# A change to a kernel

A Trainium2 kernel in Tile for eight cores. Each change is traced through the code before it is run; then its result is given, and at the end why.

## The inputs

From the reference program:

~~~python
kernel_name = 'mk_cond_seq_d2_seqx_r8_b96f96'
~~~

The reference program's inputs, by name, type and shape, before any split over the cores:

~~~text
x: bfloat16 [2, 512, 144]
cond_1152: bfloat16 [2, 144]
L0_cond_ln1_w: bfloat16 [144]
L0_cond_ln1_b: bfloat16 [144]
L0_cond_wq: bfloat16 [144, 144]
L0_cond_wk: bfloat16 [144, 144]
L0_cond_wv: bfloat16 [144, 144]
L0_cond_wo: bfloat16 [144, 144]
L0_cond_wo_b: bfloat16 [144]
L0_cond_ln2_w: bfloat16 [144]
L0_cond_ln2_b: bfloat16 [144]
L0_cond_fc1_w: bfloat16 [144, 576]
L0_cond_fc1_b: bfloat16 [576]
L0_cond_fc2_w: bfloat16 [576, 144]
L0_cond_fc2_b: bfloat16 [144]
L0_cond_ada_w: bfloat16 [144, 864]
L0_cond_ada_b: bfloat16 [864]
L1_cond_w_adaln: bfloat16 [144, 864]
L1_cond_b_adaln: bfloat16 [864]
L1_cond_w_qkv: bfloat16 [144, 432]
L1_cond_b_qkv: bfloat16 [432]
L1_cond_w_proj: bfloat16 [144, 144]
L1_cond_b_proj: bfloat16 [144]
L1_cond_w_gate: bfloat16 [144, 4]
L1_cond_w1: bfloat16 [4, 144, 576]
L1_cond_b1: bfloat16 [4, 576]
L1_cond_w2: bfloat16 [4, 576, 144]
L1_cond_b2: bfloat16 [4, 144]
~~~

## The kernel

This version passes the check below.

~~~python
from concourse import mybir, bass
BF = mybir.dt.bfloat16
FP = mybir.dt.float16
F32 = mybir.dt.float32
I32 = mybir.dt.int32
ACT = mybir.ActivationFunctionType
OP = mybir.AluOpType
AX = mybir.AxisListType
ENG = mybir.EngineType
D = 144
H = 16
HD = 9
HID = 576
C2 = 72
NE = 4
LNEXP = "natural_log_exp_and_others"
PAIRS = [(g, hf) for g in range(4) for hf in range(2)]
NSUBS = (32, 16)
NSUB = NSUBS[0]
SHIFT = 60.0
ONE2 = 0.007826805114746094
RS_LIMIT = 1.0e30
W_NORM, W_TR, W_EV, W_GL, W_LN3 = 2, 1, 2, 0, 6
W_IF = (3, 3)
W_LN = (0, 0)
def input_shard_spec():
    return {
        "x": ("core_a", None, None),
        "cond_1152": ("core_a", None),
    }
def kernel(tc, ins, outs):
    with (
        tc.tile_pool(name="cst", bufs=1) as cst,
        tc.tile_pool(name="wrk", bufs=2) as wrk,
        tc.tile_pool(name="pbuf", bufs=8) as pbuf,
        tc.tile_pool(name="pss", bufs=2, space=bass.MemoryType.PSUM) as pss,
        tc.tile_pool(name="pst", bufs=2, space=bass.MemoryType.PSUM) as pst,
        tc.tile_pool(name="psq", bufs=1, space=bass.MemoryType.PSUM) as psq,
        tc.tile_pool(name="psa", bufs=1, space=bass.MemoryType.PSUM) as psa,
    ):
        q_v = tc.nc.vector.snap(tc.nc.vector.partition_id() % 4)
        q_p = tc.nc.tensor.snap((tc.nc.tensor.partition_id() % 4) * 128)
        pa_ = tc.nc.scalar.partition_id()
        slots = [tc.nc.scalar.snap((pa_ // 4) * 4 + (pa_ + 1 + i) % 4) for i in range(3)]
        with tc.manual_schedule(engines={ENG.PE, ENG.DVE, ENG.Activation, ENG.Pool, ENG.SP}):
            body(tc, ins, outs, cst, wrk, pbuf, pss, pst, psq, psa, q_v, q_p, slots)
def body(tc, ins, outs, cst, wrk, pbuf, pss, pst, psq, psa, q_v, q_p, slots):
    nc = tc.nc
    out = outs[0]
    V, S, G, PE, SP = nc.vector, nc.scalar, nc.gpsimd, nc.tensor, nc.sync
    def T(shape, dt=FP, name=None):
        return cst.tile(shape, dt, name=name)
    def s_tile():
        return pss.tile([128, 1024], F32, name="s", tag="s")
    def st_tile(dt=F32):
        if dt == F32:
            return pst.tile([128, 512], F32, name="st", tag="st")
        return pst.tile([128, 1024], FP, name="sth", tag="st")
    def pq_tile():
        return psq.tile([128, 512], F32, name="pq", tag="pq")
    def acc_tile():
        return psa.tile([128, 512], F32, name="acc", tag="acc")
    row = lambda ap: ap.rearrange("(o n) -> o n", o=1)
    colv = lambda ap: ap.rearrange("(c p) -> p c", p=C2)
    k72 = lambda ap: ap.rearrange("(c p) n -> p c n", p=C2)
    def kr(c):
        return C2 + 1 if c == 0 else C2
    xall = T([128, 4, D], BF, name="xall")
    cT = T([C2, 2], BF, name="cT")
    ada0 = T([C2 + 1, 2, 6 * D], BF, name="ada0")
    ada1 = T([C2 + 1, 2, 6 * D], BF, name="ada1")
    wq0 = T([C2, 2, D], BF, name="wq0")
    wk0 = T([C2, 2, D], BF, name="wk0")
    wv0 = T([128, 2, D], BF, name="wv0")
    lnp = T([C2, 4, 2], BF, name="lnp")
    wo0 = T([C2 + 1, 2, D], BF, name="wo0")
    f1 = T([128, 2, HID], BF, name="f1")
    f2 = T([128, 5, D], BF, name="f2")
    wqkv = T([128, 2, 3 * D], BF, name="wqkv")
    wo1 = T([C2 + 1, 2, D], BF, name="wo1")
    wg = T([C2, 2, NE], BF, name="wg")
    w1 = T([128, 2, NE, HID], BF, name="w1")
    w2 = T([128, NE, 5, D], BF, name="w2")
    ident = T([128, 128], name="ident")
    G.memset(ident[:], 0.0)
    G.affine_select(
        out=ident[:], in_=ident[:], compare_op=OP.not_equal, fill=1.0, base=0, pattern=[[-1, 128]],
        channel_multiplier=1,
    )
    G.memset(f1[64:128].rearrange("p c n -> p (c n)").bitcast(F32), 0.0)
    G.memset(wqkv[64:128].rearrange("p c n -> p (c n)").bitcast(F32), 0.0)
    zt = T([128, 512], name="zt")
    V.memset(zt[:].bitcast(F32), 0.0)
    sl8 = T([C2, 8, 2], F32, name="sl8")
    V.memset(sl8[:], 0.0)
    V.tensor_copy(sl8[:, 6:7, 0:1], sl8[:, bass.ds(q_v, 1), 1:2])
    V.memset(wv0[64:128].rearrange("p c n -> p (c n)").bitcast(F32), 0.0)
    adw0 = k72(ins["L0_cond_ada_w"][:, :])
    SP.dma_start(out=xall[:], in_=ins["x"][0].rearrange("(p q) d -> p q d", q=4))
    S.dma_start(out=cT[:], in_=colv(ins["cond_1152"][0]))
    SP.dma_start(out=ada0[0:C2, :, 0 : 2 * D], in_=adw0[:, :, 0 : 2 * D])
    S.preload_act_table_set(LNEXP)
    SP.dma_start(out=lnp[:, 0, :], in_=colv(ins["L0_cond_ln1_w"][:]))
    SP.dma_start(out=ada0[C2 : C2 + 1, 0, :], in_=row(ins["L0_cond_ada_b"][:]))
    SP.dma_start(out=lnp[:, 1, :], in_=colv(ins["L0_cond_ln1_b"][:]))
    SP.dma_start(out=ada0[0:C2, :, 2 * D :], in_=adw0[:, :, 2 * D :])
    SP.dma_start(out=wk0[:], in_=k72(ins["L0_cond_wk"][:, :]))
    SP.dma_start(out=wq0[:], in_=k72(ins["L0_cond_wq"][:, :]))
    SP.dma_start(out=wv0[0:C2], in_=k72(ins["L0_cond_wv"][:, :]))
    SP.dma_start(out=lnp[:, 2, :], in_=colv(ins["L0_cond_ln2_w"][:]))
    SP.dma_start(out=lnp[:, 3, :], in_=colv(ins["L0_cond_ln2_b"][:]))
    SP.dma_start(out=wo0[0:C2], in_=k72(ins["L0_cond_wo"][:, :]))
    SP.dma_start(out=wo0[C2 : C2 + 1, 0, :], in_=row(ins["L0_cond_wo_b"][:]))
    SP.dma_start(out=f1[0:C2], in_=k72(ins["L0_cond_fc1_w"][:, :]))
    SP.dma_start(out=f1[C2 : C2 + 1, 0, :], in_=row(ins["L0_cond_fc1_b"][:]))
    SP.dma_start(out=f2[:, 0:4, :], in_=ins["L0_cond_fc2_w"][0:512, :].rearrange("(k p) n -> p k n", p=128))
    SP.dma_start(out=f2[0:64, 4, :], in_=ins["L0_cond_fc2_w"][512:576, :])
    SP.dma_start(out=f2[64:65, 4, :], in_=row(ins["L0_cond_fc2_b"][:]))
    SP.dma_start(out=ada1[0:C2], in_=k72(ins["L1_cond_w_adaln"][:, :]))
    SP.dma_start(out=ada1[C2 : C2 + 1, 0, :], in_=row(ins["L1_cond_b_adaln"][:]))
    SP.dma_start(out=wqkv[0:C2], in_=k72(ins["L1_cond_w_qkv"][:, :]))
    SP.dma_start(out=wqkv[C2 : C2 + 1, 0, :], in_=row(ins["L1_cond_b_qkv"][:]))
    SP.dma_start(out=wo1[0:C2], in_=k72(ins["L1_cond_w_proj"][:, :]))
    SP.dma_start(out=wo1[C2 : C2 + 1, 0, :], in_=row(ins["L1_cond_b_proj"][:]))
    SP.dma_start(out=wg[:], in_=k72(ins["L1_cond_w_gate"][:, :]))
    for e in range(NE):
        SP.dma_start(
            out=w2[:, e, 0:4, :], in_=ins["L1_cond_w2"][e, 0:512, :].rearrange("(k p) n -> p k n", p=128)
        )
    SP.dma_start(out=w2[0:64, :, 4, :], in_=ins["L1_cond_w2"][:, 512:576, :].rearrange("e p n -> p e n"))
    SP.dma_start(out=w2[64:65, :, 4, :], in_=ins["L1_cond_b2"][:, :].rearrange("(o e) n -> o e n", o=1))
    ident_one = T([128, 1], name="ident_one")
    V.memset(ident_one[:], 1.0)
    sc = T([C2 + 1, 2], name="sc")
    V.memset(sc[64 : C2 + 1, :], 1.0)
    hmask = T([128, 4, NSUB], name="hmask")
    G.memset(hmask[:], 1.0 / 3.0)
    G.affine_select(
        out=hmask[:], in_=hmask[:], compare_op=OP.is_ge, fill=0.0, base=0, pattern=[[-32, 4], [0, NSUB]],
        channel_multiplier=1,
    )
    G.affine_select(
        out=hmask[:], in_=hmask[:], compare_op=OP.is_ge, fill=0.0, base=HD - 1, pattern=[[32, 4], [0, NSUB]],
        channel_multiplier=-1,
    )
    bmask = T([128, 4], name="bmask")
    G.memset(bmask[:], 1.0)
    G.affine_select(
        out=bmask[:], in_=bmask[:], compare_op=OP.is_ge, fill=0.0, base=0, pattern=[[-32, 4]], channel_multiplier=1
    )
    G.affine_select(
        out=bmask[:], in_=bmask[:], compare_op=OP.is_ge, fill=0.0, base=31, pattern=[[32, 4]], channel_multiplier=-1
    )
    wkp = [T([128, 2, H, 32], BF, name="wkp%d" % l) for l in range(2)]
    wqp = [T([128, 2, H, 32], BF, name="wqp%d" % l) for l in range(2)]
    sB = T([C2 + 1, 2, 128], name="sB")
    eps = T([128, 2], F32, name="eps")
    V.memset(eps[:, 0:1], 1e-5)
    V.memset(eps[:, 1:2], 1e-6)
    z32 = lambda t: t[:].rearrange("p c h d -> p (c h d)").bitcast(F32)
    V.memset(z32(wkp[0]), 0.0)
    V.memset(wkp[0][64 : C2 + 1, 0, :, HD], 3.0)
    V.memset(wkp[0][64 : C2 + 1, 0, :, HD + 1], -3.0 * SHIFT)
    V.memset(wkp[0][64:C2, 0, :, HD : HD + 2], 0.0)
    G.memset(z32(wqp[0]), 0.0)
    G.memset(wqp[0][64 : C2 + 1, 0, :, HD + 1], 1.0)
    G.memset(wqp[0][64:C2, 0, :, HD + 1], 0.0)
    hT0 = T([128, 2, 512], name="hT0")
    def hpad(eng, t, c1=True):
        f32 = lambda ap: ap.bitcast(F32)
        eng.memset(f32(t[64:128, :, :].rearrange("p c n -> p (c n)")), 0.0)
        if c1:
            eng.memset(t[64 : C2 + 1, 0, :], 1.0)
    Ms = [T([128, 4, 4, 32], name="M%d" % l) for l in range(2)]
    for m_ in Ms:
        G.memset(m_[:].rearrange("p a b c -> p (a b c)").bitcast(F32), 0.0)
    xh = T([128, 4, D], name="xh")
    xown = T([128, 1, D], F32, name="xown")
    for i in range(3):
        S.copy(sl8[:, 7:8, 0:1], sl8[:, bass.ds(slots[i], 1), 1:2])
    mv = T([128, 4, 2], F32, name="mv0")
    rs0 = T([128, 4], F32, name="rs0")
    sts6 = T([128, 4, 6], F32, name="sts6")
    cc_ = T([C2, 2], F32, name="cc_")
    se = T([C2, 2], F32, name="se")
    V.tensor_scalar(out=cc_[:], in0=cT[:], scalar1=-80.0, scalar2=None, op0=OP.max)
    S.activation(se[:], cc_[:], ACT.Exp, scale=-1.0)
    for c in range(2):
        S.copy(hT0[64:128, c, :], zt[64:128, :])
    V.bn_stats(sts6[:, 0, :], xall[:, 0, :])
    V.bn_stats(sts6[:, 1, :], xall[:, 1, :])
    V.tensor_scalar(out=se[:], in0=se[:], scalar1=1.0, scalar2=None, op0=OP.add)
    V.bn_stats(sts6[:, 2, :], xall[:, 2, :])
    V.reciprocal(se[:], se[:])
    V.bn_stats(sts6[:, 3, :], xall[:, 3, :])
    V.tensor_tensor(out=sc[0:C2, :], in0=se[:], in1=cT[:], op=OP.mult)
    for j in range(4):
        V.bn_aggr(mv[:, j, :], sts6[:, j, :])
    V.memset(hT0[64 : C2 + 1, 0, :].bitcast(F32), ONE2)
    def rstd(dst, var, n, e):
        t = wrk.tile([128, 4], F32, name="lnv")
        S.activation(t[:, 0:n], var, ACT.Ln, bias=eps[:, e : e + 1])
        S.activation(dst, t[:, 0:n], ACT.Exp, scale=-0.5)
    rstd(rs0[:], mv[:, :, 1], 4, 0)
    def mod_cols(ada, idx, p, o):
        for i in idx:
            for cc in range(2):
                for kc in range(2):
                    k = kr(kc)
                    PE.matmul(
                        p[0:C2, o : o + 1], ada[0:k, kc, i * D + cc * C2 : i * D + (cc + 1) * C2], sc[0:k, kc : kc + 1],
                        start=(kc == 0), stop=(kc == 1),
                    )
                o += 1
    g_sb = [T([128, 2, D], F32, name="g%d" % l) for l in range(2)]
    A0 = T([C2, 2, 2], F32, name="A0")
    B0 = T([C2, 2, 2], F32, name="B0")
    def affine0(l, p, part=2):
        if part != 1:
            V.scalar_tensor_tensor(out=A0[:, l, :], in0=p[0:C2, 2:4], scalar=1.0, in1=lnp[:, 2 * l, :], op0=OP.add, op1=OP.mult)
            V.scalar_tensor_tensor(out=B0[:, l, :], in0=p[0:C2, 2:4], scalar=1.0, in1=lnp[:, 2 * l + 1, :], op0=OP.add, op1=OP.mult)
        if part != 0:
            V.tensor_tensor(out=B0[:, l, :], in0=p[0:C2, 0:2], in1=B0[:, l, :], op=OP.add)
    acc = acc_tile()
    wt = [acc]
    def warm(n, cols=512):
        for _ in range(n):
            PE.matmul(
                wt[0][:, 512 - cols : 512], zt[:, 0:128], zt[:, 0:cols], start=wt[0] is not acc, stop=True,
                skip_group_check=True,
            )
    def pad(dst, n):
        for _ in range(n):
            PE.matmul(dst, zt[:, 0:128], zt[:, 0:1], start=True, stop=True)
    def acc_zero(n=160):
        PE.matmul(acc[:, 0:n], zt[:, 0:128], zt[:, 0:n], start=True, stop=True, skip_group_check=True)
    acc_zero(512)
    warm(6)
    PE.matmul(
        acc[:, 384:512], zt[:, 0:128], zt[:, bass.ds(q_p, 128)], start=False, stop=True, skip_group_check=True
    )
    pm = s_tile()
    mod_cols(ada0, (0, 1), pm, 0)
    wpad = lambda w: w.rearrange("p c (h d) -> p c h d", d=HD)
    G.tensor_copy(sB[0 : C2 + 1, :, :], sc[:, :].unsqueeze(2).to_broadcast([C2 + 1, 2, 128]))
    G.tensor_copy(wkp[0][0:C2, :, :, 0:HD], wpad(wk0[:]))
    def gates(ada, l, p):
        for n, i in enumerate((2, 5)):
            for kc in range(2):
                k = kr(kc)
                PE.matmul(
                    p[:, n * D : (n + 1) * D], sB[0:k, kc, :], ada[0:k, kc, i * D : (i + 1) * D],
                    start=(kc == 0), stop=(kc == 1),
                )
    def norm0(eng, j):
        eng.tensor_scalar(
            out=xh[:, j, :], in0=xall[:, j, :], scalar1=mv[:, j, 0:1], scalar2=rs0[:, j : j + 1],
            op0=OP.subtract, op1=OP.mult,
        )
    pts = [[st_tile(FP), st_tile(FP)]]
    pts.append([
        psq.tile([128, 1024], FP, name="pqh", tag="pq"), pss.tile([128, 2048], FP, name="sh", tag="s"),
    ])
    nmr = T([128, 1], F32, name="nmr")
    V.scalar_tensor_tensor(
        out=nmr[:], in0=mv[:, 3, 0:1], scalar=-1.0, in1=rs0[:, 3:4], op0=OP.mult, op1=OP.mult
    )
    norm0(V, 0)
    affine0(0, pm, 0)
    norm0(V, 1)
    affine0(0, pm, 1)
    norm0(V, 2)
    S.activation(xh[:, 3, :], xall[:, 3, :], ACT.Identity, scale=rs0[:, 3:4], bias=nmr[:])
    G.tensor_copy(wqp[0][0:C2, :, :, 0:HD], wpad(wq0[:]))
    warm(1)
    gates(ada0, 0, acc)
    S.copy(g_sb[0][:].rearrange("p a b -> p (a b)"), acc[:, 0 : 2 * D])
    for j in range(4):
        for c in range(2):
            PE.transpose(
                pts[j // 2][c][0:C2, (j % 2) * 128 : (j % 2 + 1) * 128], xh[:, j, c * C2 : (c + 1) * C2], ident[:]
            )
    for hf in range(2):
        hs = slice(hf * 256, hf * 256 + 256)
        S.activation(hT0[0:C2, 1, hs], pts[hf][1][0:C2, 0:256], ACT.Identity, bias=B0[:, 0, 1:2], scale=A0[:, 0, 1:2])
        V.tensor_scalar(
            out=hT0[0:C2, 0, hs], in0=pts[hf][0][0:C2, 0:256], scalar1=A0[:, 0, 0:1], scalar2=B0[:, 0, 0:1],
            op0=OP.mult, op1=OP.add,
        )
    vh = T([128, 4, H, 10], name="vh")
    oT = T([C2 + 1, 2, 128], name="oT")
    h2 = T([128, 2, 128], name="h2")
    hm = T([128, 5, 128], name="hm")
    hO1 = T([128, 2, 128], name="hO1")
    lg = T([128, 8], F32, name="lg")
    hme = T([128, NE, 5, 128], name="hme")
    kT = T([128, 4, 512], name="kT")
    qT = T([128, 4, 128], name="qT")
    wo_f = [T([C2 + 1, 2, D], name="wof%d" % l) for l in range(2)]
    f2_f = T([128, 5, D], name="f2f")
    w2_f = T([128, NE, 5, D], name="w2f")
    G.memset(vh[:, :, :, HD], 1.0)
    G.memset(oT[64 : C2 + 1, 0, :], 1.0)
    h4 = T([128, 2, 128], name="h4")
    hT1 = T([128, 2, 3, 128], name="hT1")
    G.memset(w1[64:128, 0].rearrange("p e n -> p (e n)").bitcast(F32), 0.0)
    G.memset(w1[64:128, 1].rearrange("p e n -> p (e n)").bitcast(F32), 0.0)
    for c in range(2):
        SP.dma_start(
            out=w1[0:C2, c, :, :], in_=ins["L1_cond_w1"][:, c * C2 : (c + 1) * C2, :].rearrange("e p h -> p e h")
        )
    SP.dma_start(out=w1[C2 : C2 + 1, 0, :, :], in_=ins["L1_cond_b1"][:, :].rearrange("(o e) h -> o e h", o=1))
    hpad(G, h2)
    hpad(G, hO1)
    hpad(G, h4)
    G.memset(hT1[64:128].rearrange("p c i n -> p (c i n)").bitcast(F32), 0.0)
    G.memset(hm[64:65, 4, :], 1.0)
    G.memset(lg[:], -3.0e38)
    G.memset(hme[64:65, :, 4, :], 1.0)
    def fold_wo(wo, l):
        G.tensor_tensor(out=wo_f[l][:, 0, :], in0=wo[:, 0, :], in1=g_sb[l][0 : C2 + 1, 0, :], op=OP.mult)
        G.tensor_tensor(out=wo_f[l][0:C2, 1, :], in0=wo[0:C2, 1, :], in1=g_sb[l][0:C2, 0, :], op=OP.mult)
    def fold_w2(dst, src, l):
        for k in range(5):
            n = 128 if k < 4 else 65
            G.tensor_tensor(out=dst[0:n, k, :], in0=src[0:n, k, :], in1=g_sb[l][0:n, 1, :], op=OP.mult)
    accv = acc[:, 0:160].rearrange("p (h d) -> p h d", d=10)
    r_ = T([128, H], F32, name="r_")
    o_ = T([128, H, HD], name="o_")
    o2 = o_[:].rearrange("p h d -> p (h d)")
    wcol = lambda w, c, g: w[:, c, 4 * g : 4 * g + 4, :].rearrange("p h d -> p (h d)")
    third = 1.0 / 3.0
    def qmm(L, dst, g, q_rhs, first):
        for c in range(2):
            PE.matmul(
                dst, wcol(wqp[L], c, g), q_rhs(c, 128), start=(first and c == 0), stop=True, skip_group_check=True,
            )
    def kmm(L, dst, g, rhs):
        for c in range(2):
            PE.matmul(dst, wcol(wkp[L], c, g), rhs(c, 128), start=(c == 0), stop=(c == 1))
    kms = [T([128, 4, 4, NSUBS[l]], name="km%d" % l) for l in range(2)]
    def kmask(L, src, g, n):
        ns = NSUBS[L]
        V.tensor_tensor(
            out=kms[L][:, g : g + n, :, :], in0=src.unsqueeze(2).to_broadcast([128, n, 4, ns]),
            in1=hmask[:, :, 0:ns].unsqueeze(1).to_broadcast([128, n, 4, ns]), op=OP.mult,
        )
    def ssub(L, dst, g):
        PE.matmul(
            dst, qT[:, g, :], kms[L][:, g, :, :].rearrange("p h k -> p (h k)"), start=True, stop=True,
        )
    def redsub(M, src, g, n):
        ns = NSUBS[1] if M is Ms[1] else NSUBS[0]
        V.tensor_reduce(
            out=M[:, g : g + n, :, HD].rearrange("p a b -> p (a b)"),
            in_=src[:, 0 : n * 4 * ns].rearrange("p (h k) -> p h k", k=ns), axis=AX.X, op=OP.max, negate=True,
        )
    def mmm(M, dst, g):
        PE.matmul(
            dst, M[:, g, :, :].rearrange("p a b -> p (a b)"), ident[:], start=False, stop=True, skip_group_check=True,
        )
    def qdiag(dst, src, g):
        V.tensor_tensor(
            out=dst[:, g, :, :], in0=src.unsqueeze(1).to_broadcast([128, 4, 128]),
            in1=bmask[:].unsqueeze(2).to_broadcast([128, 4, 128]), op=OP.mult,
        )
    def st_mm(unit, qA):
        t = s_tile()
        for b, (g, kb) in enumerate(unit):
            PE.matmul(
                t[:, b * 512 : (b + 1) * 512], kT[:, g, kb * 128 : (kb + 1) * 128],
                qA[:, g, :, :].rearrange("p h q -> p (h q)"), start=True, stop=True,
            )
        return t
    def expu(t, n=2, split=False):
        P = pbuf.tile([128, 1024], BF, name="Pu", tag="Pu")
        if split:
            S.activation(P[:, 0:512], t[:, 0:512], ACT.Exp)
            S.activation(P[:, 512:1024], t[:, 512:1024], ACT.Exp)
        else:
            S.activation(P[:, 0 : n * 512], t[:, 0 : n * 512], ACT.Exp)
        return P
    def pv(unit, P):
        for b, (g, kb) in enumerate(unit):
            for r in range(4):
                h = 4 * g + r
                PE.matmul(
                    accv[:, h, :], P[:, b * 512 + r * 128 : b * 512 + (r + 1) * 128], vh[:, kb, h, :],
                    start=False, stop=True, skip_group_check=True,
                )
    def norm_v(c):
        hs = slice(8 * c, 8 * c + 8)
        V.reciprocal(r_[:, hs], accv[:, hs, HD])
        V.tensor_tensor(
            out=o_[:, hs, :], in0=accv[:, hs, 0:HD], in1=r_[:, hs].unsqueeze(2).to_broadcast([128, 8, HD]), op=OP.mult
        )
    def tr_c(c):
        po = st_tile(FP)
        PE.transpose(po[0:C2, 0:128], o2[:, c * C2 : (c + 1) * C2], ident[:])
        V.tensor_copy(oT[0:C2, c, :], po[0:C2, 0:128])
    def proj(L, pp, c):
        k = kr(c)
        PE.matmul(pp[:, 0:D], oT[0:k, c, :], wo_f[L][0:k, c, :], start=(c == 0), stop=(c == 1))
    x1s = [T([128, D], F32, name="x1_%d" % l) for l in range(2)]
    def resid(L, pp):
        xres = xown[:] if L == 0 else x2[:].unsqueeze(1)
        V.tensor_tensor(out=x1s[L][:].unsqueeze(1), in0=pp[:, 0:D].unsqueeze(1), in1=xres, op=OP.add)
    def tail(L, pp, mid=None):
        rm = T([128, 1], F32, name="rm%d" % L)
        ub = T([128, 1], name="ub%d" % L)
        fl = T([1, 1], I32, name="fl%d" % L)
        gelu = (ACT.Gelu, ACT.Gelu_apprx_tanh)[L]
        wt[0] = s_tile()
        proj(L, pp, 0)
        warm(W_NORM)
        norm_v(1)
        V.tensor_reduce(out=rm[:], in_=accv[:, :, HD], axis=AX.X, op=OP.max)
        po = st_tile(FP)
        PE.transpose(po[0:C2, 0:128], o2[:, C2:D], ident[:])
        V.tensor_scalar(out=ub[:], in0=rm[:], scalar1=RS_LIMIT, scalar2=None, op0=OP.is_gt)
        V.tensor_copy(oT[0:C2, 1, :], po[0:C2, 0:128])
        warm(W_TR)
        proj(L, pp, 1)
        pf_ = s_tile()
        PE.matmul(pf_[0:1, 0:1], ub[:], ident_one[:], start=True, stop=True)
        resid(L, pp)
        if mid is not None:
            mid()
        warm(W_IF[L])
        ln_stats(L, lambda: V.tensor_copy(fl[:], pf_[0:1, 0:1]))
        ln_rstd(L, L)
        S.preload_act_table(gelu)
        ln_xb(L)
        v = nc.values_load(fl[0:1, 0:1], engines=[ENG.PE, ENG.DVE, ENG.Activation], min_val=0, max_val=128)
        with tc.If(v != 0):
            S.preload_act_table_set(LNEXP)
            attention_exact(L)
            ln_stats(L)
            ln_rstd(L, L)
            S.preload_act_table(gelu)
            ln_xb(L)
        wt[0] = acc
    mvb = [T([128, 2], F32, name="mvb%d" % l) for l in range(3)]
    rsb = [T([128, 1], F32, name="rsb%d" % l) for l in range(3)]
    def ln_stats(L, mid=None):
        st = wrk.tile([128, 6], F32, name="st6")
        V.bn_stats(st[:], (x1s[L] if L < 2 else x2)[:])
        if mid is not None:
            mid()
        V.bn_aggr(mvb[L][:], st[:])
    def ln_rstd(L, e):
        rstd(rsb[L][:], mvb[L][:, 1:2], 1, e)
    xbs = [T([128, D], name="xb%d" % l) for l in range(3)]
    def ln_xb(L):
        x = x1s[L] if L < 2 else x2
        V.tensor_scalar(
            out=xbs[L][:], in0=x[:], scalar1=mvb[L][:, 0:1], scalar2=rsb[L][:, 0:1], op0=OP.subtract, op1=OP.mult
        )
    def ln_apply(L, dst, A, B, act, wm=0):
        xb = xbs[L]
        warm(wm)
        if L == 2:
            pad(acc[:, 511:512], 18)
        p = [st_tile(FP), st_tile(FP)]
        for c in range(2):
            PE.transpose(p[c][0:C2, 0:128], xb[:, c * C2 : (c + 1) * C2], ident[:])
        for c in range(2):
            if c == 1 and act:
                S.activation(dst[0:C2, 1, :], p[1][0:C2, 0:128], ACT.Identity, bias=B[:, 1:2], scale=A[:, 1:2])
            else:
                V.tensor_scalar(
                    out=dst[0:C2, c, :], in0=p[c][0:C2, 0:128], scalar1=A[:, c : c + 1], scalar2=B[:, c : c + 1],
                    op0=OP.mult, op1=OP.add,
                )
    def attention_exact(L):
        Mx = T([128, 4, 4, 32], name="Mx%d" % L)
        qm = T([128, 4, 4, 128], name="qm%d" % L)
        qx = T([128, 4, 4, 128], name="qx%d" % L)
        V.memset(Mx[:].rearrange("p a b c -> p (a b c)").bitcast(F32), 0.0)
        acc_zero()
        for g in range(4):
            qdiag(qm, qT[:, g, :], g)
            for hf in range(2):
                s = s_tile()
                for i in range(2):
                    PE.matmul(
                        s[:, i * 512 : (i + 1) * 512], qm[0:128, g, 2 * hf + i, :], kT[:, g, :], start=True, stop=True
                    )
                V.tensor_reduce(
                    out=Mx[:, g, 2 * hf : 2 * hf + 2, HD], in_=s[:].rearrange("p (a b) -> p a b", a=2),
                    axis=AX.X, op=OP.max, negate=True,
                )
            pq = st_tile()
            PE.matmul(
                pq[:, 0:128], Mx[:, g, :, :].rearrange("p a b -> p (a b)"), ident[:], start=True, stop=True,
            )
            qdiag(qx, pq[:, 0:128], g)
            V.tensor_tensor(out=qx[:, g, :, :], in0=qx[:, g, :, :], in1=qm[:, g, :, :], op=OP.add)
            for i in range(2):
                unit = ((g, 2 * i), (g, 2 * i + 1))
                pv(unit, expu(st_mm(unit, qx)))
        pp = st_tile()
        for c in range(2):
            norm_v(c)
            tr_c(c)
            proj(L, pp, c)
        resid(L, pp)
    every = T([C2 + 1, 8, 256], name="every")
    groups = [list(range(8))]
    A1 = T([C2, 2, 2], F32, name="A1")
    B1 = T([C2, 2, 2], F32, name="B1")
    x2 = T([128, D], F32, name="x2")
    q0 = lambda c, k: hT0[0:k, c, bass.ds(q_p, 128)]
    q1 = lambda c, k: hO1[0:k, c, :]
    with tc.collective(replica_groups=groups, shared_outs=[every[:]], sems=1) as cc:
        (recv,) = cc.sems
        M = Ms[0]
        h0 = lambda lo, hi: lambda c, k: hT0[0:k, c, lo:hi]
        qA = T([128, 4, 4, 128], name="qA0")
        ks = st_tile()
        for g in range(4):
            kmm(0, ks[:, g * NSUB : (g + 1) * NSUB], g, h0(0, NSUB))
        ksv = ks[:, 0 : 4 * NSUB].rearrange("p (g k) -> p g k", g=4)
        kmask(0, ksv[:, 0:1], 0, 1)
        kmask(0, ksv[:, 1:4], 1, 3)
        ka = s_tile()
        pq = pq_tile()
        q0c = acc[:, 0:128]
        qc = lambda g: pq[:, (g - 1) * 128 : g * 128]
        kmm(0, ka[:, 0:256], 0, h0(0, 256))
        qmm(0, q0c, 0, q0, True)
        kb_ = st_tile()
        kmm(0, kb_[:, 0:256], 0, h0(256, 512))
        S.copy(qT[:, 0, :], q0c)
        S.mul(kT[:, 0, 256:512], kb_[:, 0:256], third)
        for g in (1, 2, 3):
            qmm(0, qc(g), g, q0, g == 1)
        ss = ka[:, 512 : 512 + 4 * NSUB]
        ssub(0, ss, 0)
        redsub(M, ss, 0, 1)
        V.tensor_scalar(out=kT[:, 0, 0:256], in0=ka[:, 0:256], scalar1=third, scalar2=None, op0=OP.mult)
        S.copy(qT[:, 1:4, :].rearrange("p a b -> p (a b)"), pq[:, 0:384])
        vt = s_tile()
        for j in range(4):
            for c in range(2):
                PE.matmul(
                    vt[:, j * 256 : j * 256 + D], hT0[:, c, j * 128 : (j + 1) * 128], wv0[:, c, :],
                    start=(c == 0), stop=(c == 1),
                )
        S.copy(
            vh[:, :, :, 0:HD], vt[:].rearrange("p (j n) -> p j n", j=4)[:, :, 0:D].rearrange("p j (h d) -> p j h d", d=HD)
        )
        mmm(M, q0c, 0)
        qdiag(qA, q0c, 0)
        s3 = st_tile()
        k1 = st_tile()
        kmm(0, k1[:], 1, h0(0, 512))
        S.mul(kT[:, 1, :], k1[:], third)
        for g in (1, 2, 3):
            ssub(0, s3[:, (g - 1) * 4 * NSUB : g * 4 * NSUB], g)
        redsub(M, s3, 1, 3)
        units = [((0, 0),), ((0, 1),)]
        units += [((g, 2 * i), (g, 2 * i + 1)) for g in range(4) for i in range(2) if g + i > 0]
        P = {}
        def su(u, split=False):
            P[u] = expu(st_mm(units[u], qA), len(units[u]), split)
        PE.matmul(acc[:, :], kT[:, 0, 0:128], qA[:, 0, :, :].rearrange("p h q -> p (h q)"), start=True, stop=True)
        P[0] = expu(acc, 1)
        su(1)
        for g in (1, 2, 3):
            mmm(M, qc(g), g)
        su(2)
        qdiag(qA, qc(1), 1)
        qdiag(qA, qc(2), 2)
        kmm(0, acc[:, :], 2, h0(0, 512))
        V.tensor_scalar(out=kT[:, 2, :], in0=acc[:, :], scalar1=third, scalar2=None, op0=OP.mult)
        su(3)
        k3 = st_tile()
        kmm(0, k3[:], 3, h0(0, 512))
        qdiag(qA, qc(3), 3)
        V.tensor_scalar(out=kT[:, 3, :], in0=k3[:], scalar1=third, scalar2=None, op0=OP.mult)
        su(4)
        V.tensor_copy(xown[:], xall[:, bass.ds(q_v, 1), :])
        acc_zero()
        pv(units[0], P[0])
        su(5)
        pv(units[1], P[1])
        pv(units[2], P[2])
        su(6)
        pv(units[3], P[3])
        pv(units[4], P[4])
        norm_v(0)
        su(7)
        pv(units[5], P[5])
        su(8, True)
        gm = st_tile()
        mod_cols(ada0, (3, 4), gm, 0)
        affine0(1, gm)
        fold_wo(wo0, 0)
        fold_w2(f2_f, f2, 0)
        tr_c(0)
        pp = st_tile()
        pv(units[6], P[6])
        pv(units[7], P[7])
        pv(units[8], P[8])
        pm3 = pq_tile()
        tail(0, pp, lambda: (gates(ada1, 1, pm3), mod_cols(ada1, (0, 1, 3, 4), pm3, 2 * D)))
        ln_apply(0, h2, A0[:, 1, :], B0[:, 1, :], False, W_LN[0])
        warm(W_EV)
        for l in range(2):
            o = 2 * D + 4 * l
            V.tensor_scalar(out=A1[:, l, :], in0=pm3[0:C2, o + 2 : o + 4], scalar1=1.0, scalar2=None, op0=OP.add)
            V.tensor_copy(B1[:, l, :], pm3[0:C2, o : o + 2])
        V.tensor_copy(g_sb[1][:].rearrange("p a b -> p (a b)"), pm3[:, 0 : 2 * D])
        pf1 = [s_tile(), s_tile(), st_tile()]
        for k in range(5):
            n = 128 if k < 4 else 64
            o = (k % 2) * 128
            for c in range(2):
                PE.matmul(
                    pf1[k // 2][0:n, o : o + 128], f1[:, c, k * 128 : k * 128 + n], h2[:, c, :],
                    start=(c == 0), stop=(c == 1),
                )
        for a in range(2):
            S.activation(hm[:, 2 * a : 2 * a + 2, :].rearrange("p a b -> p (a b)"), pf1[a][:, 0:256], ACT.Gelu)
        S.activation(hm[0:64, 4, :], pf1[2][0:64, 0:128], ACT.Gelu)
        S.preload_act_table_set(LNEXP)
        warm(W_GL)
        pf = st_tile()
        for k in range(5):
            kk = 128 if k < 4 else 65
            PE.matmul(pf[:, 0:D], hm[0:kk, k, :], f2_f[0:kk, k, :], start=(k == 0), stop=(k == 4))
        V.tensor_tensor(out=x2[:], in0=pf[:, 0:D], in1=x1s[0][:], op=OP.add)
        ln_stats(2)
        ln_rstd(2, 1)
        ln_xb(2)
        ln_apply(2, hO1, A1[:, 0, :], B1[:, 0, :], True, W_LN3)
        warm(W_EV)
        for w, off, isk in ((wkp[1], D, True), (wqp[1], 0, False)):
            G.memset(z32(w), 0.0)
            if isk:
                G.memset(w[64 : C2 + 1, 0, :, HD], 3.0)
                G.memset(w[64 : C2 + 1, 0, :, HD + 1], -3.0 * SHIFT)
            else:
                G.memset(w[64 : C2 + 1, 0, :, HD + 1], 1.0)
            src = wqkv[:, :, off : off + D].rearrange("p c (h d) -> p c h d", d=HD)
            G.memset(w[64:C2, 0, :, HD : HD + 2], 0.0)
            G.tensor_copy(w[0 : C2 + 1, 0, :, 0:HD], src[0 : C2 + 1, 0])
            G.tensor_copy(w[0:C2, 1, :, 0:HD], src[0:C2, 1])
        cc.remote_dma_broadcast_einops(
            every[:], hO1[0 : C2 + 1].rearrange("p c n -> p (c n)"), remote_sem=recv, repeat="R p f -> S p R f"
        )
        cc.wait_inc(recv, 16, acquire=[every[:]])
    fin = T([128, 8, D], BF, name="fin")
    with tc.collective(replica_groups=groups, shared_outs=[fin[:]], sems=1) as cc:
        (recv,) = cc.sems
        M = Ms[1]
        wv = wqkv[:, :, 2 * D :]
        qA = T([128, 4, 4, 128], name="qA1")
        vmm = lambda dst, lhs: [
            PE.matmul(dst, lhs(c, 128), wv[:, c, :], start=(c == 0), stop=(c == 1)) for c in range(2)
        ]
        pq = pq_tile()
        qc = lambda g: pq[:, 0:128] if g == 0 else acc[:, (g - 1) * 128 : g * 128]
        kA = st_tile()
        kB = st_tile()
        kB3 = kB[:, 0:384].rearrange("p (a b) -> p a b", a=3)
        kmm(1, kA[:, 0:128], 0, q1)
        qmm(1, qc(0), 0, q1, True)
        for g in (1, 2, 3):
            kmm(1, kB3[:, g - 1, :], g, q1)
        ns4 = 4 * NSUBS[1]
        kmask(1, kA[:, 0 : NSUBS[1]].unsqueeze(1), 0, 1)
        kmask(1, kB3[:, :, 0 : NSUBS[1]], 1, 3)
        S.copy(qT[:, 0, :], qc(0))
        S.mul(kT[:, 0, 0:128], kA[:, 0:128], third)
        qmm(1, qc(1), 1, q1, True)
        ss0 = s_tile()
        ssub(1, ss0[:, 0:ns4], 0)
        for g in (2, 3):
            qmm(1, qc(g), g, q1, False)
        S.copy(qT[:, 1:4, :].rearrange("p a b -> p (a b)"), acc[:, 0:384])
        for i in range(3):
            S.copy(
                hT1[0 : C2 + 1, :, i, :].unsqueeze(1),
                every[:, bass.ds(slots[i], 1), :].rearrange("p o (c n) -> p o c n", c=2),
            )
        S.mul(kT[:, 1:4, 0:128], kB3, third)
        redsub(M, ss0, 0, 1)
        ss1 = s_tile()
        pad(ss1[:, 1000:1001], 11)
        mmm(M, qc(0), 0)
        qdiag(qA, qc(0), 0)
        ssub(1, ss1[:, 0:ns4], 1)
        va = ss1[:, 512 : 512 + D]
        vmm(va, q1)
        redsub(M, ss1, 1, 1)
        V.tensor_copy(vh[:, 0, :, 0:HD], va.rearrange("p (a d) -> p a d", d=HD))
        ko0 = st_tile()
        pad(ko0[:, 500:501], 19)
        fold_wo(wo1, 1)
        for e in range(NE):
            fold_w2(w2_f[:, e], w2[:, e], 1)
        units = [
            ((0, 0),), ((1, 0),), ((0, 1), (0, 2)), ((0, 3), (1, 1)), ((1, 2), (1, 3)), ((2, 0), (3, 0)),
            ((2, 1), (2, 2)), ((2, 3), (3, 1)), ((3, 2), (3, 3)),
        ]
        oth = lambda c, k: hT1[0:k, c, :, :].rearrange("p i n -> p (i n)")
        P = {}
        def kother(g):
            k_ = st_tile()
            kmm(1, k_[:, 0:384], g, oth)
            V.tensor_scalar(out=kT[:, g, 128:512], in0=k_[:, 0:384], scalar1=third, scalar2=None, op0=OP.mult)
        su(0)
        mmm(M, qc(1), 1)
        kmm(1, ko0[:, 0:384], 0, oth)
        S.mul(kT[:, 0, 128:512], ko0[:, 0:384], third)
        qdiag(qA, qc(1), 1)
        kother(1)
        su(1)
        ss2 = st_tile()
        for g in (2, 3):
            ssub(1, ss2[:, (g - 2) * ns4 : (g - 1) * ns4], g)
        redsub(M, ss2, 2, 2)
        su(2)
        for g in (2, 3):
            mmm(M, qc(g), g)
        qdiag(qA, qc(2), 2)
        qdiag(qA, qc(3), 3)
        su(3)
        vb = st_tile()
        for i in range(3):
            vmm(vb[:, i * D : (i + 1) * D], lambda c, k: hT1[0:k, c, i, :])
        V.tensor_copy(
            vh[:, 1:4, :, 0:HD].rearrange("p a h d -> p (a h) d"), vb[:, 0 : 3 * D].rearrange("p (a d) -> p a d", d=HD)
        )
        su(4)
        kother(2)
        acc_zero()
        su(5)
        kother(3)
        su(6)
        pv(units[0], P[0])
        pv(units[1], P[1])
        pv(units[2], P[2])
        su(7)
        pv(units[3], P[3])
        pv(units[4], P[4])
        norm_v(0)
        su(8, True)
        wt[0] = pq_tile()
        warm(1)
        tr_c(0)
        pv(units[5], P[5])
        pv(units[6], P[6])
        pp = st_tile()
        pv(units[7], P[7])
        pv(units[8], P[8])
        tail(1, pp)
        ln_apply(1, h4, A1[:, 1, :], B1[:, 1, :], False, W_LN[1])
        warm(W_EV)
        m8 = T([128, 8], F32, name="m8")
        nb = T([128, 1], F32, name="nb")
        tg = T([128, NE], F32, name="tg")
        cw = T([128, NE], F32, name="cw")
        w1f = w1[:].rearrange("p c e h -> p c (e h)")
        main = [s_tile()]
        def fc1(e):
            for k in range(4):
                for c in range(2):
                    PE.matmul(
                        main[e][:, k * 128 : (k + 1) * 128], w1f[:, c, e * HID + k * 128 : e * HID + (k + 1) * 128],
                        h4[:, c, :], start=(c == 0), stop=(c == 1),
                    )
        def act1(e):
            S.activation(hme[:, e, 0:4, :].rearrange("p a b -> p (a b)"), main[e][:, 0:512], ACT.Gelu_apprx_tanh)
        fc1(0)
        act1(0)
        pg = pq_tile()
        for c in range(2):
            PE.matmul(pg[:, 0:NE], h4[0:C2, c, :], wg[:, c, :], start=(c == 0), stop=(c == 1))
        tl = st_tile()
        for e in range(NE):
            for c in range(2):
                PE.matmul(
                    tl[0:64, e * 128 : (e + 1) * 128], w1f[:, c, e * HID + 512 : (e + 1) * HID], h4[:, c, :],
                    start=(c == 0), stop=(c == 1),
                )
        S.activation(hme[0:64, :, 4, :], tl[0:64, :].rearrange("p (e n) -> p e n", e=NE), ACT.Gelu_apprx_tanh)
        V.tensor_copy(lg[:, 0:NE], pg[:, 0:NE])
        V.max(out=m8[:], in_=lg[:])
        V.tensor_scalar(out=nb[:], in0=m8[:, 0:1], scalar1=m8[:, 1:2], scalar2=-0.5, op0=OP.add, op1=OP.mult)
        S.activation(tg[:], lg[:, 0:NE], ACT.Tanh, bias=nb[:, 0:1])
        V.tensor_scalar(out=tg[:], in0=tg[:], scalar1=0.5, scalar2=0.5, op0=OP.mult, op1=OP.add)
        V.scalar_tensor_tensor(
            out=cw[:], in0=lg[:, 0:NE], scalar=m8[:, 1:2], in1=tg[:], op0=OP.is_ge, op1=OP.mult
        )
        ys = [x1s[1]]
        def fc2(e):
            pb = s_tile() if e % 2 else st_tile()
            for k in range(5):
                kk = 128 if k < 4 else 65
                PE.matmul(pb[:, 0:D], hme[0:kk, e, k, :], w2_f[0:kk, e, k, :], start=(k == 0), stop=(k == 4))
            ny = T([128, D], F32 if e < 3 else BF, name="y_%d" % e)
            V.scalar_tensor_tensor(
                out=ny[:], in0=pb[:, 0:D], scalar=cw[:, e : e + 1], in1=ys[-1][:], op0=OP.mult, op1=OP.add
            )
            ys.append(ny)
        main.append(s_tile())
        fc1(1)
        act1(1)
        main.append(st_tile())
        fc1(2)
        act1(2)
        fc2(0)
        main.append(pq_tile())
        fc1(3)
        act1(3)
        for e in range(1, 4):
            fc2(e)
        y = ys[-1]
        cc.remote_dma_broadcast_einops(fin[:], y[:], remote_sem=recv, repeat="R p f -> S p R f")
        cc.wait_inc(recv, 16, acquire=[fin[:]])
        SP.dma_start(
            out=out.rearrange("b (p q) d -> p b (q d)", q=4), in_=fin[:].rearrange("p (b q) d -> p b (q d)", q=4)
        )
~~~

## The check

Each version is built for the chip and then run in the instruction-level simulator with its race detector on. The run must end, and the outputs must be finite and agree with the reference within bounds. A version can fail by a data race, a semaphore race, a deadlock, NaN or inf, wrong values, a read of memory that it has not written, or a refusal by the build. The simulator fills memory that was never written with NaN and refuses most reads of bytes that still belong to an earlier tile. Tile gives a tile its slot at its first write; tiles of one tag take their slots in the order in which the code first writes them, while other ready work may be reordered; a deadlock over slots is found when the kernel is built.

## Change 1, to the kernel above

~~~diff
--- before.py
+++ after.py
@@ -74,7 +74,7 @@
     wv0 = T([128, 2, D], BF, name="wv0")
     lnp = T([C2, 4, 2], BF, name="lnp")
     wo0 = T([C2 + 1, 2, D], BF, name="wo0")
-    f1 = T([128, 2, HID], BF, name="f1")
+    f1 = T([128, 2, 640], BF, name="f1")
     f2 = T([128, 5, D], BF, name="f2")
     wqkv = T([128, 2, 3 * D], BF, name="wqkv")
     wo1 = T([C2 + 1, 2, D], BF, name="wo1")
@@ -88,6 +88,8 @@
         channel_multiplier=1,
     )
     G.memset(f1[64:128].rearrange("p c n -> p (c n)").bitcast(F32), 0.0)
+    G.memset(f1[0:64, :, HID:640], 0.0)
+    G.memset(w2[0:64, 1::2, 4, :], 0.0)
     G.memset(wqkv[64:128].rearrange("p c n -> p (c n)").bitcast(F32), 0.0)
     zt = T([128, 512], name="zt")
     V.memset(zt[:].bitcast(F32), 0.0)
@@ -111,8 +113,8 @@
     SP.dma_start(out=lnp[:, 3, :], in_=colv(ins["L0_cond_ln2_b"][:]))
     SP.dma_start(out=wo0[0:C2], in_=k72(ins["L0_cond_wo"][:, :]))
     SP.dma_start(out=wo0[C2 : C2 + 1, 0, :], in_=row(ins["L0_cond_wo_b"][:]))
-    SP.dma_start(out=f1[0:C2], in_=k72(ins["L0_cond_fc1_w"][:, :]))
-    SP.dma_start(out=f1[C2 : C2 + 1, 0, :], in_=row(ins["L0_cond_fc1_b"][:]))
+    SP.dma_start(out=f1[0:C2, :, 0:HID], in_=k72(ins["L0_cond_fc1_w"][:, :]))
+    SP.dma_start(out=f1[C2 : C2 + 1, 0, 0:HID], in_=row(ins["L0_cond_fc1_b"][:]))
     SP.dma_start(out=f2[:, 0:4, :], in_=ins["L0_cond_fc2_w"][0:512, :].rearrange("(k p) n -> p k n", p=128))
     SP.dma_start(out=f2[0:64, 4, :], in_=ins["L0_cond_fc2_w"][512:576, :])
     SP.dma_start(out=f2[64:65, 4, :], in_=row(ins["L0_cond_fc2_b"][:]))
@@ -127,8 +129,13 @@
         SP.dma_start(
             out=w2[:, e, 0:4, :], in_=ins["L1_cond_w2"][e, 0:512, :].rearrange("(k p) n -> p k n", p=128)
         )
-    SP.dma_start(out=w2[0:64, :, 4, :], in_=ins["L1_cond_w2"][:, 512:576, :].rearrange("e p n -> p e n"))
-    SP.dma_start(out=w2[64:65, :, 4, :], in_=ins["L1_cond_b2"][:, :].rearrange("(o e) n -> o e n", o=1))
+    for i in range(2):
+        SP.dma_start(
+            out=w2[64 * i : 64 * i + 64, i::2, 4, :], in_=ins["L1_cond_w2"][i::2, 512:576, :].rearrange("e p n -> p e n")
+        )
+        SP.dma_start(
+            out=w2[64 - 64 * i : 65 - 64 * i, i::2, 4, :], in_=ins["L1_cond_b2"][i::2, :].rearrange("(o e) n -> o e n", o=1)
+        )
     ident_one = T([128, 1], name="ident_one")
     V.memset(ident_one[:], 1.0)
     sc = T([C2 + 1, 2], name="sc")
@@ -316,13 +323,15 @@
     G.memset(hT1[64:128].rearrange("p c i n -> p (c i n)").bitcast(F32), 0.0)
     G.memset(hm[64:65, 4, :], 1.0)
     G.memset(lg[:], -3.0e38)
-    G.memset(hme[64:65, :, 4, :], 1.0)
+    G.memset(hme[64:65, 0::2, 4, :], 1.0)
+    G.memset(hme[0:64, 1::2, 4, :], 0.0)
+    G.memset(hme[0:1, 1::2, 4, :], 1.0)
     def fold_wo(wo, l):
         G.tensor_tensor(out=wo_f[l][:, 0, :], in0=wo[:, 0, :], in1=g_sb[l][0 : C2 + 1, 0, :], op=OP.mult)
         G.tensor_tensor(out=wo_f[l][0:C2, 1, :], in0=wo[0:C2, 1, :], in1=g_sb[l][0:C2, 0, :], op=OP.mult)
-    def fold_w2(dst, src, l):
+    def fold_w2(dst, src, l, last=65):
         for k in range(5):
-            n = 128 if k < 4 else 65
+            n = 128 if k < 4 else last
             G.tensor_tensor(out=dst[0:n, k, :], in0=src[0:n, k, :], in1=g_sb[l][0:n, 1, :], op=OP.mult)
     accv = acc[:, 0:160].rearrange("p (h d) -> p h d", d=10)
     r_ = T([128, H], F32, name="r_")
@@ -614,11 +623,10 @@
         V.tensor_copy(g_sb[1][:].rearrange("p a b -> p (a b)"), pm3[:, 0 : 2 * D])
         pf1 = [s_tile(), s_tile(), st_tile()]
         for k in range(5):
-            n = 128 if k < 4 else 64
             o = (k % 2) * 128
             for c in range(2):
                 PE.matmul(
-                    pf1[k // 2][0:n, o : o + 128], f1[:, c, k * 128 : k * 128 + n], h2[:, c, :],
+                    pf1[k // 2][:, o : o + 128], f1[:, c, k * 128 : (k + 1) * 128], h2[:, c, :],
                     start=(c == 0), stop=(c == 1),
                 )
         for a in range(2):
@@ -700,7 +708,7 @@
         pad(ko0[:, 500:501], 19)
         fold_wo(wo1, 1)
         for e in range(NE):
-            fold_w2(w2_f[:, e], w2[:, e], 1)
+            fold_w2(w2_f[:, e], w2[:, e], 1, 128 if e % 2 else 65)
         units = [
             ((0, 0),), ((1, 0),), ((0, 1), (0, 2)), ((0, 3), (1, 1)), ((1, 2), (1, 3)), ((2, 0), (3, 0)),
             ((2, 1), (2, 2)), ((2, 3), (3, 1)), ((3, 2), (3, 3)),
@@ -780,13 +788,14 @@
         for c in range(2):
             PE.matmul(pg[:, 0:NE], h4[0:C2, c, :], wg[:, c, :], start=(c == 0), stop=(c == 1))
         tl = st_tile()
-        for e in range(NE):
+        for a in range(2):
             for c in range(2):
                 PE.matmul(
-                    tl[0:64, e * 128 : (e + 1) * 128], w1f[:, c, e * HID + 512 : (e + 1) * HID], h4[:, c, :],
+                    tl[:, a * 128 : (a + 1) * 128], w1[:, c, 2 * a : 2 * a + 2, 512:HID], h4[:, c, :],
                     start=(c == 0), stop=(c == 1),
                 )
-        S.activation(hme[0:64, :, 4, :], tl[0:64, :].rearrange("p (e n) -> p e n", e=NE), ACT.Gelu_apprx_tanh)
+        tl3 = tl[:, 0:256].rearrange("p (a n) -> p a n", a=2)
+        S.activation(hme[0:64, 0::2, 4, :], tl3[0:64], ACT.Gelu_apprx_tanh)
         V.tensor_copy(lg[:, 0:NE], pg[:, 0:NE])
         V.max(out=m8[:], in_=lg[:])
         V.tensor_scalar(out=nb[:], in0=m8[:, 0:1], scalar1=m8[:, 1:2], scalar2=-0.5, op0=OP.add, op1=OP.mult)
@@ -799,7 +808,7 @@
         def fc2(e):
             pb = s_tile() if e % 2 else st_tile()
             for k in range(5):
-                kk = 128 if k < 4 else 65
+                kk = 128 if k < 4 or e % 2 else 65
                 PE.matmul(pb[:, 0:D], hme[0:kk, e, k, :], w2_f[0:kk, e, k, :], start=(k == 0), stop=(k == 4))
             ny = T([128, D], F32 if e < 3 else BF, name="y_%d" % e)
             V.scalar_tensor_tensor(
@@ -809,6 +818,7 @@
         main.append(s_tile())
         fc1(1)
         act1(1)
+        S.activation(hme[64:128, 1::2, 4, :], tl3[64:128], ACT.Gelu_apprx_tanh)
         main.append(st_tile())
         fc1(2)
         act1(2)
~~~

### Trace

1. The diff, hunk by hunk.
- `f1` widens from [128,2,576] to [128,2,640] BF, which adds 256 B per partition.
- Two new Pool memsets: `f1[0:64, :, HID:640]` and `w2[0:64, 1::2, 4, :]`.
- The `f1` DMAs now target columns 0:HID.
- The `w2` chunk-4 DMAs are split by parity. Even experts keep rows 0:64 with the bias in row 64; odd experts get rows 64:128 with the bias in row 0.
- The `hme` chunk-4 memsets follow the same split, and `fold_w2` gains `last`.
- The fc1 loop of layer 0 always uses 128 columns into `pf1[k // 2]`.
- The `fold_w2` calls in layer 1 pass 128 for odd experts and 65 for even ones.
- `tl` becomes two pairs of 128-column matmuls and two activations. The second activation is placed after `act1(1)`.
- `fc2` contracts 128 rows of chunk 4 for odd experts.

2. Is any byte of the wider `f1` unwritten when fc1 reads it? `G.memset(f1[64:128].rearrange(...).bitcast(F32), 0.0)` covers 1280 BF elements, 640 fp32 words, on rows 64–127. The new memset covers rows 0–63, columns 576–639. The DMAs cover rows 0–71 of columns 0–575, then row 72 of c=0. Row 72 of c=1 and rows 73–127 stay zero. The union is all of [128,2,640]. The DMA overlaps the zeroing on rows 64–72, and Tile derives that write-after-write from the accesses.

3. Layer-0 fc1 trips. For k=0, columns 0:128 go to `pf1[0][:, 0:128]`. For k=3, columns 384:512 go to `pf1[1][:, 128:256]`. For k=4, columns 512:640 go to `pf1[2][:, 0:128]`, where output rows 64–127 come from zero weights. The reader is `S.activation(hm[0:64, 4, :], pf1[2][0:64, 0:128], ACT.Gelu)`, so those rows are never used and `hm[64:65, 4, :]` stays 1.0. `h2` is padded on rows 64–127 by `hpad(G, h2)`. This place gives the old values.

4. `w2` DMAs by hand. For i=0: destination `w2[0:64, 0::2, 4, :]`, experts 0 and 2, shape [64,2,144]; the source `[0::2, 512:576, :]` rearranged is [64,2,144]. The bias goes to `w2[64:65, 0::2, 4, :]`, shape [1,2,144]. For i=1: destination `w2[64:128, 1::2, 4, :]`, experts 1 and 3; the bias rows are 64-64=0 to 65-64=1, so `w2[0:1, 1::2, 4, :]`. The partition is dim 0 throughout and the experts are a free step, so the rule of the Trainium skill's SBUF page, that partitions come from dim 0 alone, is kept.

5. Can the zeroing erase the bias of odd experts? `G.memset(w2[0:64, 1::2, 4, :], 0.0)` comes before the DMA loop in the code, and the bias DMA overlaps it on row 0. Tile records the dependency, so the DMA waits for Pool and lands last. The memset is early in Pool's order and depends on no DMA, so there is no cycle. The `w2[:, e, 0:4, :]` loads touch other chunks.

6. Folding. For e=1, `last=128`: `w2_f[0:128, 1, 4, :]` is `w2[0:128, 1, 4, :]` times `g_sb[1][0:128, 1, :]`. Row 0 is the bias, rows 1–63 are zero, rows 64–127 are the weights; all are written. For e=0, 65 rows are read as before. `fold_w2(f2_f, f2, 0)` takes the default 65. `g_sb[1]` holds the gate broadcast over 128 rows, so moving weights to other partitions changes no scale.

7. `hme` chunk 4. Even: row 64 is 1.0 and rows 0–63 come from the first activation. Odd: rows 0–63 are zeroed, then row 0 becomes 1.0, both on Pool; partition 0 belongs to the same Q7 core in each instruction, and Tile tracks the overlap as well. Rows 64–127 come from the second activation. `fc2(1)` with kk=128 thus adds 1·b2·g plus 63 zero products plus 64 real products. `fc2(0)` with kk=65 is unchanged. No unwritten row is read.

8. The packed `tl` matmuls. For a=0: `w1[:, c, 0:2, 512:HID]` has free shape [2,64], element steps 576 and 1, so stationary columns 0–63 are expert 0 and 64–127 expert 1. For a=1: experts 2 and 3 into `tl[:, 128:256]`. `tl3` is [128,2,128]; `tl3[0:64]` has experts 0, 2 and matches `hme[0:64, 0::2, 4, :]`; `tl3[64:128]` has experts 1, 3 and matches `hme[64:128, 1::2, 4, :]`. Shapes are [64,2,128] on both sides and start partitions are equal at 64.

9. Is a stationary operand with two free dims legal? The skill describes an operand as a start address with step/count pairs, and 576 fits the 16-bit step. The column count is 128, equal to the output's partitions. The tensor-engine page mentions packed or strided reads for fast weight load, but only with a single column step; it does not say how two free dims are handled. No printed line refuses it; some doubt over the builder remains.

10. Accumulation in the `tl` bank. a=0 finishes (c=0 start, c=1 stop) before a=1's start clears the written-bits of the bank. The data of a=0 stays, as the PSUM page states that only bits are cleared, and nothing adds to it later. Only columns 0–255 are read, all written.

11. Does the later read of `tl` upset the "st" slots? With two slots, `tl` has one, `main[2]` takes the other after `ln_apply`'s reads, and `fc2(0)`'s `pb` takes the slot of `tl`. That `pb` waits for the second `tl` activation, which sits on ScalarE after `act1(1)` and before `act1(2)`. `act1(1)` needs only `fc1(1)`, earlier on TensorE than `fc2(0)`. The wait chain ends. `fc1(2)` writes another bank than `tl`, so its overlap with that read is no bank collision.

12. `fc2(1)` reads `hme[0:128, 1, 4, :]` after the second activation by the tracked dependency. Table choice is untroubled: the added activation uses the same function as `act1(1)` directly before it. Space grows by 256 B; the large tiles (eight `Pu` at 2 KiB, `w1` 9216 B, four exact-path masks at 4 KiB, and the rest) sum to a little over half of the roughly 208 KiB, so it is not close.

13. Weighing. No data, order or slot fault was found, and the arithmetic is preserved. The riskiest new access is the `fc2` read of all 128 rows of `hme` and `w2_f` for odd experts, closed by `G.memset(hme[0:64, 1::2, 4, :], 0.0)` and `G.memset(w2[0:64, 1::2, 4, :], 0.0)`. The remaining doubt is the builder's acceptance of the [2,64] stationary operand. The version is expected to pass.

Verdict before the run: it passes the check (chance of passing: 85 in 100).

### Result

The version was refused by the build.

~~~text
AssertionError: matmul: the stationary operand (lhsT) lowers to [[4608, 128], [576, 2], [1, 64]], which must be a [K, M] pattern with exactly one free dimension (got 3 dims including the partition dim); slice or rearrange lhsT so its free dims merge (the compiler back end: "RHS AP can only have one free dimension")
~~~

## Trying a fix

The message refuses a stationary operand of three dims. Its numbers belong to the changed tail matmul: `w1` has a row of 2·4·576 = 4608 elements, and `w1[:, c, 2 * a : 2 * a + 2, 512:HID]` gives two experts 576 apart and 64 adjacent columns each. Since 576 is not 64, the dims cannot merge into the one free dimension that the build demands. Step 9 had only left this as a doubt. A repair can make 128 tail columns adjacent in `w1` while keeping the packing of two experts. Storing every expert's 512 main columns first and the four tails from column 2048 does so without more space. The loads of weights and bias and the columns of `fc1` must follow that layout. Two 64-column matmuls per pair would undo the packing.

~~~diff
--- before.py
+++ after.py
@@ -313,9 +313,15 @@
     G.memset(w1[64:128, 0].rearrange("p e n -> p (e n)").bitcast(F32), 0.0)
     G.memset(w1[64:128, 1].rearrange("p e n -> p (e n)").bitcast(F32), 0.0)
-    for c in range(2):
+    w1f = w1[:].rearrange("p c e h -> p c (e h)")
+    for lo, hi, off in ((0, 512, 0), (512, HID, NE * 512)):
+        w1d = w1f[:, :, off : off + NE * (hi - lo)].rearrange("p c (e h) -> p c e h", e=NE)
+        for c in range(2):
+            SP.dma_start(
+                out=w1d[0:C2, c, :, :],
+                in_=ins["L1_cond_w1"][:, c * C2 : (c + 1) * C2, lo:hi].rearrange("e p h -> p e h"),
+            )
         SP.dma_start(
-            out=w1[0:C2, c, :, :], in_=ins["L1_cond_w1"][:, c * C2 : (c + 1) * C2, :].rearrange("e p h -> p e h")
-        )
-    SP.dma_start(out=w1[C2 : C2 + 1, 0, :, :], in_=ins["L1_cond_b1"][:, :].rearrange("(o e) h -> o e h", o=1))
+            out=w1d[C2 : C2 + 1, 0, :, :], in_=ins["L1_cond_b1"][:, lo:hi].rearrange("(o e) h -> o e h", o=1)
+        )
     hpad(G, h2)
     hpad(G, hO1)
@@ -778,5 +784,5 @@
                 for c in range(2):
                     PE.matmul(
-                        main[e][:, k * 128 : (k + 1) * 128], w1f[:, c, e * HID + k * 128 : e * HID + (k + 1) * 128],
+                        main[e][:, k * 128 : (k + 1) * 128], w1f[:, c, e * 512 + k * 128 : e * 512 + (k + 1) * 128],
                         h4[:, c, :], start=(c == 0), stop=(c == 1),
                     )
@@ -792,5 +798,5 @@
             for c in range(2):
                 PE.matmul(
-                    tl[:, a * 128 : (a + 1) * 128], w1[:, c, 2 * a : 2 * a + 2, 512:HID], h4[:, c, :],
+                    tl[:, a * 128 : (a + 1) * 128], w1f[:, c, NE * 512 + a * 128 : NE * 512 + (a + 1) * 128], h4[:, c, :],
                     start=(c == 0), stop=(c == 1),
                 )
~~~

Each tail operand becomes one run of 128 columns: 2048–2175 for experts 0 and 1, 2176–2303 for 2 and 3. Main and tail loads cover all 2304 columns, and the zeroing of rows 64–127 still precedes them. Space is unchanged; the `w1` loads grow from three to six. The risk lies in the split views and in later lines that the refusal hid, mainly the two activations and the wider `fc2`. Their shapes and slots agree by hand, so a pass is likely. Chance of passing: 88 in 100.

The patched version passed the check.

The pass confirms that the builder accepts one run of 128 columns, and that the new loads, `fc1` columns, both tail activations and the 128-row `fc2` agree; the patched version was not run on a chip. No hunk was tested alone. The patch cures the fault, keeping two experts per tail matmul and adding no ordering. It gives up only the single load per slice of `w1`, three loads becoming six; no other printed stationary operand needs mending.

## Why change 1 failed

The rule comes from the build's own assertion: a stationary operand is a [K, M] pattern whose M side is one free dimension, or several that merge into one. Before the change the tail loop met it with `w1f[:, c, e * HID + 512 : (e + 1) * HID]`, one expert's contiguous run. Taking a single expert per matmul was what protected those lines.

On a chip. The build refuses this version, so no program exists and nothing reaches a chip.

The trace in hindsight. Step 9 went wrong. It put the right question, "Is a stationary operand with two free dims legal?", and checked that 576 fits the 16-bit step, but settled for "No printed line refuses it" and some doubt over the builder. It took the general statement that an operand is a start address with step/count pairs as leave for two free dims here. That statement describes what the chip's encoding can hold, which is a different question from what the build accepts.

The printed code gave a hint: where stationary weights span several dims, `wcol` flattens them with `.rearrange("p h d -> p (h d)")`, `mmm` does the like with `M[:, g, :, :]`, and the old tail used the flattened `w1f`. The new call alone passes a stationary slice that still spans two free dims. Step 8 wrote out the steps 576 and 1 for this operand but used them only to check the column order; set against the count of 64, they show that the slice cannot be flattened. Step 13 kept the doubt but ranked the `fc2` rows as riskiest.

To carry over. When a change packs several weight blocks into one matmul's stationary operand, write out its step/count pairs and check that the free dims merge into one: the outer step must equal the inner count times the inner step.
